# A change to a kernel

A Trainium2 kernel in raw Bass. Each change is traced through the code before it is run; then its result is given, and at the end why.

## The inputs

From the reference program:

~~~python
kernel_name = 'mk_gnn_preln_d1_gnn_r8_b86b4c'
_drawn_inputs = setup_inputs
def setup_inputs(seed: int=0):
    np.random.seed(seed)
    _w = jnp.asarray
    def _rec_inputs():
        import jax
        import jax.numpy as jnp
        _gk = jax.random.key(seed)
        x = -0.000202 + 1 * jax.random.normal(jax.random.fold_in(_gk, 1), (12500, 64), jnp.float32)
        src = jax.random.randint(jax.random.fold_in(_gk, 2), (400000,), 0, 12500, jnp.int32)
        dst = jax.random.randint(jax.random.fold_in(_gk, 3), (400000,), 0, 12500, jnp.int32)
        _o = jnp.argsort(dst, stable=True)
        src = src[_o]
        dst = dst[_o]
        return (x, src, dst)
    x, src, dst = _rec_inputs()
    def _L0_gnn_setup():
        import jax, jax.numpy as jnp
        import numpy as np
        N = 12500
        E = 150000
        D = 64
        L = 3
        key = jax.random.key(seed)
        ks = jax.random.split(key, 8)
        s = 1.0 / np.float32(np.sqrt(D))
        x = jax.random.normal(ks[0], (N, D), jnp.float32)
        edge_index = jax.random.randint(ks[1], (2, E), 0, N, dtype=jnp.int32)
        W1 = jax.random.normal(ks[2], (L, D, D), jnp.float32) * s
        b1 = jnp.zeros((L, D), jnp.float32)
        W2 = jax.random.normal(ks[3], (L, D, D), jnp.float32) * s
        b2 = jnp.zeros((L, D), jnp.float32)
        Wf = jax.random.normal(ks[4], (D, D), jnp.float32) * s
        bf = jnp.zeros((D,), jnp.float32)
        return {'x': x, 'edge_index': edge_index, 'W1': W1, 'b1': b1, 'W2': W2, 'b2': b2, 'Wf': Wf, 'bf': bf}
    _L0_gnn_all = _L0_gnn_setup()
    _L0_gnn_in = {k: v for k, v in _L0_gnn_all.items() if k in ('W1', 'b1', 'W2', 'b2', 'Wf', 'bf')}
    del _L0_gnn_all
    return {'x': x, 'src': src, 'dst': dst, 'L0_gnn_W1': _L0_gnn_in['W1'], 'L0_gnn_b1': _L0_gnn_in['b1'], 'L0_gnn_W2': _L0_gnn_in['W2'], 'L0_gnn_b2': _L0_gnn_in['b2'], 'L0_gnn_Wf': _L0_gnn_in['Wf'], 'L0_gnn_bf': _L0_gnn_in['bf']}
def setup_inputs(seed=0):
    import zlib
    import numpy as np
    out = dict(_drawn_inputs(seed))
    spreads = {'L0_gnn_b1': (0.0, 0.1), 'L0_gnn_b2': (0.0, 0.1), 'L0_gnn_bf': (0.0, 2.0)}
    factors = {'x': 119.276}
    for name, (base, spread) in spreads.items():
        noise = np.random.default_rng([zlib.crc32(name.encode()), seed]).standard_normal(out[name].shape)
        drawn = base * np.exp(spread * noise) if base else spread * noise
        out[name] = jnp.asarray(drawn.astype(out[name].dtype))
    for name, factor in factors.items():
        out[name] = (out[name] * factor).astype(out[name].dtype)
    return out
~~~

## The kernel

This version passes the check below. Parts that the changes do not touch are left out, as marked.

~~~python
from contextlib import ExitStack
import numpy as np
import concourse.bass as bass
# ... lines 4 to 10 stand in the diff
P = 128
N, D, L, E = 12500, 64, 3, 400000
KT = -(-N // P)
# ... lines 14 to 21 stand in the diff
GRAN = 16
ROWS = E // GRAN
FAN = 32
TOP = -(-ROWS // FAN)
LAST_START = ROWS - WIN // GRAN
# ... lines 27 to 34 stand in the diff
ROUND = 12582912.0
BIG = 1 << 24
BATCH = 2
BKEYS = BATCH * TRIO
# ... lines 39 to 53 stand in the diff
LN_SUM_TO_MEAN = 1.0 / D
def gnn_kernel(nc, x, src, dst, W1, b1, W2, b2, Wf, bf, out):
    ctx = ExitStack()
    with ctx:
        def sb(name, shape, dt):
            return ctx.enter_context(nc.sbuf_tensor(name, shape, dt))
# ... lines 60 to 65 left out
        packed_dram = scratch("packed_dram", (E,), I32)
        h0_dram = scratch("h0_dram", (NP, D), F32)
        h_dram = scratch("h_dram", (NP, D), F32)
# ... lines 69 to 75 stand in the diff
        W1s = sb("W1s", [P, L, D], F32)
        W2s = sb("W2s", [D, L, D], F32)
        Wfs = sb("Wfs", [D, D], F32)
        b1s = sb("b1s", [D, L], F32)
        b2s = sb("b2s", [D, L], F32)
        b2row = sb("b2row", [P, L, D], F32)
        bfrow = sb("bfrow", [P, D], F32)
# ... lines 83 to 88 stand in the diff
        node_hi = sb("node_hi", [P, WT], F32)
        cnt = sb("cnt", [P, WT], F32)
        row = sb("row", [P, WT], F32)
        row_i = sb("row_i", [P, WT], I32)
        start_i = sb("start_i", [P, WT], I32)
# ... lines 94 to 107 stand in the diff
            if len(shape) == 2:
                v = v.rearrange("p (a b) -> p a b", a=shape[0])
            if len(shape) == 3:
                v = v.rearrange("p (a b c) -> p a b c", a=shape[0], b=shape[1])
            return v, at + n
        dst_t, at = view(0, [PC], I32, PK)
        src_t, at = view(at, [PC], I32, PK)
        pa, at = view(at, [PC], F32, PK)
        pb, at = view(at, [PC], F32, PK)
        pc, at = view(at, [PC], I32, PK)
        firsts, at = view(at, [ROWS // PK], I32, PK)
        first_i, at = view(at, [TOP], I32, 1)
        first_f, at = view(at, [TOP], F32, 1)
        keys, at = view(0, [4 * WT, KEYS], F16)
        win, end = view(at, [WT, WIN], I32)
        win_row, end = view(end, [WT, WIN], I32)
        win_rowf = win_row.bitcast(F32)
# ... lines 125 to 140 stand in the diff
        V, at = view(at, [SBC], F32, D)
        x_t, at = view(at, [SBT, D], F32)
        out_t, at = view(at, [SBT, D], F32)
        tile_h, at = view(0, [D], F32)
        tile_agg, at = view(at, [D], F32)
        tile_x, at = view(at, [D], F32)
        tile_z, at = view(at, [D], F32)
        tile_hn, at = view(at, [D], F32)
        tile_m, at = view(at, [D], F32)
        zT_g, at = view(at, [P], F32, D)
        uT_g, at = view(at, [P], F32, D)
        hT_g, at = view(at, [P], F32, D)
        vT_g, at = view(at, [P], F32, D)
        e_dst, at = view(at, [1], I32)
        e_src, at = view(at, [1], I32)
        e_to, at = view(at, [1], I32)
        e_srcf, at = view(at, [1], F32)
        e_seen, at = view(at, [1], F32)
        e_msg, at = view(at, [D], F32)
        e_agg, at = view(at, [D], F32)
        e_diag, at = view(at, [P], F32)
# ... lines 162 to 182 stand in the diff
        es = [{n: sem(f"edges_{n}_{l}") for n in (
            "dst_loaded", "src_loaded", "messages", "sums", "vector", "tensor", "added")} for l in range(L)]
        counts_loaded = [sem(f"counts_loaded_{r}") for r in range(RING)]
        counts_stored = [s["counts_stored_0"], s["counts_stored_1"]]
        chain = [0]
        def link(ins, eng):
            chain[0] += 1
            ins.then_inc(s["vector_chain"], 1)
            eng.wait_ge(s["vector_chain"], chain[0])
        passed = {e: sem(f"waits_passed_{e}") for e in ("sync", "scalar", "tensor", "gpsimd")}
        def wait_alone(eng, semaphore, value):
            eng.wait_ge(semaphore, value)
            if not isinstance(value, int):
                eng.sem_inc(passed[{"SP": "sync", "Activation": "scalar", "PE": "tensor", "Pool": "gpsimd"}[eng.engine.name]], 1)
        TILE_SIGNALS = {"tensor": [3] + [6] * (L - 1) + [4], "scalar": [2] + [4] * (L - 1) + [3],
                        "vector": [2] + [3] * (L - 1) + [3], "loaded": [16] + [32] * (L - 1) + [48],
                        "stored": [16] + [32] * (L - 1) + [16]}
        EDGE_CHUNKS = E // P
        def tiles_before(kind, l, t):
            each = TILE_SIGNALS[kind]
            return t * each[l + 1] + KT * sum(each[:l + 1])
        def general(eng, tile, edges):
            eng.wait_ge(s["verdict"], 2)
            fine = eng.value_load(good_i[0:1, 0:1], min_val=0, max_val=1)
            with eng.If(fine < 1):
                for l in range(-1, L):
                    if tile is not None:
                        with eng.Fori(0, KT - 1) as i:
# ... lines 211 to 216 left out
        def _(sp):
# ... lines 218 to 223 left out
            for to, frm in weights:
                if to.ndim == 3 and to.shape[0] == P and frm.ndim == 2:
                    to = to.rearrange("p l d -> p (l d)")
# ... lines 227 to 237 left out
            sp.dma_start(packed_dram.rearrange("(p c) -> p c", p=PK), pc).then_inc(s["packed_stored"], 16)
            sp.wait_ge(s["h0_made"], 1)
# ... lines 240 to 268 stand in the diff
                    if l == L - 1:
                        load_x(i)
# ... lines 271 to 288 stand in the diff
                n = TAIL if isinstance(i, int) else P
                sp.dma_start(tile_h, (h0_dram if l <= 0 else h_dram)[rows, :]).then_inc(gs["loaded"], 16)
                if l >= 0:
                    sp.dma_start(tile_agg, agg_dram[rows, :]).then_inc(gs["loaded"], 16)
                if l == L - 1:
                    sp.dma_start(tile_x[0:n], x[ds(i * P, n), :]).then_inc(gs["loaded"], 16)
                before = tiles_before("vector", l, i)
# ... lines 296 to 304 left out
            def edges(l):
# ... lines 306 to 309 left out
                with sp.Fori(0, EDGE_CHUNKS) as c:
                    sp.dma_start(e_dst, dst[ds(c * P, P)].unsqueeze(1)).then_inc(es[l]["dst_loaded"], 16)
                    sp.dma_start(e_src, src[ds(c * P, P)].unsqueeze(1)).then_inc(es[l]["src_loaded"], 16)
# ... lines 313 to 315 left out
        def _(pool):
            nc.gpsimd.memset(msg[:, KT - 1, :], 0.0).then_inc(s["x_padded"], 1)
            pool.wait_ge(s["x_padded"], 1)
            pool.dma_start(msg[:, 0:KT - 1, :], x[0:(KT - 1) * P, :].rearrange("(k p) d -> p k d", p=P)).then_inc(
# ... lines 320 to 336 stand in the diff
            pool.wait_ge(s["firsts_stored"], 32)
            for t in range(WT):
# ... lines 339 to 347 left out
            pool.wait_ge(s["h0_kept"], -(-KT // 4))
            pool.wait_ge(s["keys_kept"], WT)
# ... lines 350 to 356 stand in the diff
                            [P, KEYS, 2])).then_inc(s["keys_copied"], 1)
                if not first:
                    pool.wait_ge(s["hidden0_done"], i)
                nc.gpsimd.tensor_copy(hS[:], hT[0:D, ds(i * 2 * P, 2 * P)]).then_inc(s["h_copied"], 1)
# ... lines 361 to 363 left out
            for l in range(L):
                pool.wait_ge(s["peak_made"], l + 1)
                nc.gpsimd.partition_all_reduce(scal[:, l, 1:2], scal[:, l, 0:1], P, bass.bass_isa.ReduceOp.max).then_inc(
                    s["peak_shared"], 1)
                if l == L - 1:
# ... lines 369 to 375 stand in the diff
            def edges(l):
                if l == 0:
# ... lines 378 to 391 left out
        def _(dve):
            v = nc.vector
            dve.wait_ge(s["dst_loaded"], 16)
            v.tensor_copy(firsts, dst_t.rearrange("p (c g) -> p c g", g=GRAN)[:, :, 0]).then_inc(s["firsts_made"], 1)
            dve.wait_ge(s["src_loaded"], 16)
# ... lines 397 to 408 stand in the diff
            v.tensor_copy(first_f, first_i).then_inc(s["tops_cast"], 1)
            dve.wait_ge(s["tops_spread"], 1)
            dve.wait_ge(s["packed_stored"], 16)
            half = TOP // 2
# ... lines 413 to 443 left out
            v.tensor_scalar(start_i[:], row[:], float(LAST_START), None, ALU.min).then_inc(s["starts_found"], 1)
            dve.wait_ge(s["windows_gathered"], 16 * WT)
            link(v.tensor_scalar(win_row, win, LO_BITS, None, ALU.arith_shift_right), dve)
            link(v.tensor_scalar(win, win, (1 << LO_BITS) - 1, None, ALU.bitwise_and), dve)
# ... lines 448 to 462 stand in the diff
                    last = v.tensor_copy(trio[OVER:P, :, :, 2], over[OVER:P, :, :, 1])
                last.then_inc(s["keys_kept"], 1)
            dve.wait_ge(s["keys_kept"], WT)
            def hot_tile(i, first):
                def compare_keys(out, width, key):
                    v_shape = [P, BKEYS, width // 2, 2]
                    return v.tensor_tensor(
# ... lines 470 to 502 stand in the diff
                v.tensor_reduce(c[0], peak[:, 0:peaks], AX.X, ALU.max).then_inc(s["peak_made"], 1)
                dve.wait_ge(s["peak_shared"], l + 1)
# ... lines 505 to 508 left out
                v.tensor_scalar(c[5], c[4], 2.0 ** 14, None, ALU.mult).then_inc(s["scale_made"], 1)
                for n in range(SPLIT):
                    t = slice(n * SBT, (n + 1) * SBT)
# ... lines 512 to 561 stand in the diff
            v.tensor_tensor(good_i[:], good[0:1, 2:3], good[0:1, 3:4], ALU.mult).then_inc(s["verdict"], 1)
            def tile(l, i):
                if l == -1 and isinstance(i, int):
                    v.memset(msg[:], 0.0).then_inc(gs["zeros_made"], 1)
# ... lines 566 to 603 left out
        def _(act):
# ... lines 605 to 607 left out
            for n in range(-(-KT // 4)):
                w = min(4, KT - 4 * n) * P
                act.wait_ge(s["h0_turned"], n + 1)
                last = a.copy(hT[0:D, n * 4 * P:n * 4 * P + w], ps[0:D, 2 + n % 2, 0:w])
# ... lines 612 to 626 stand in the diff
                        a.activation(uS[:], ps[0:D, 6, 0:2 * P], ACT.Relu, bias=b1s[:, 0:1]).then_inc(
# ... lines 628 to 631 left out
            def epilogue(l, i):
                g = i + l * SB
                for b in range(SBB):
                    act.wait_ge(s["u_done"], g * SBB + b + 1)
                    a.activation(U[:, b * NB:(b + 1) * NB], ps[0:D, 4 + b % 2, 0:NB], ACT.Relu,
                                 bias=b1s[:, l:l + 1]).then_inc(s["u_kept"], 1)
# ... lines 638 to 646 stand in the diff
                    act.wait_ge(s["v_done"], g * SBB + b + 1)
                    a.activation(V[:, b * NB:(b + 1) * NB], ps[0:D, 4 + b % 2, 0:NB], ACT.Relu,
                                 bias=b1s[:, l + 1:l + 2]).then_inc(s["v_kept"], 1)
            for l in range(L):
                act.wait_ge(s["scale_made"], l + 1)
                if l == 0:
                    act.wait_ge(s["message_kept"], BUILD)
# ... lines 654 to 660 left out
            def tile(l, i):
# ... lines 662 to 665 left out
                if l >= 0:
                    act.wait_ge(gs["tensor"], pe_before + 2)
                    a.activation(uT_g, ps[0:D, 1, 0:P], relu, bias=b1s[:, l:l + 1]).then_inc(gs["scalar"], 1)
                    act.wait_ge(gs["tensor"], pe_before + 3)
                    a.activation(hT_g, ps[0:D, 2, 0:P], plain, bias=b2s[:, l:l + 1]).then_inc(gs["scalar"], 1)
                if l < L - 1:
                    act.wait_ge(gs["tensor"], pe_before + (2 if l == -1 else 5))
                    a.activation(vT_g, ps[0:D, 4, 0:P], relu, bias=b1s[:, l + 1:l + 2]).then_inc(gs["scalar"], 1)
            general(act, tile, None)
# ... lines 675 to 681 stand in the diff
                last = t.matmul(ps[:, j, 0:half], ones[0:1, :], first_f[:, j * half:(j + 1) * half], start=True, stop=True)
            last.then_inc(s["tops_spread"], 1)
            pe.wait_ge(s["h0_made"], 1)
            for n in range(-(-KT // 4)):
                if n >= 2:
                    pe.wait_ge(s["h0_kept"], n - 1)
                for j in range(min(4, KT - 4 * n)):
                    last = t.transpose(ps[0:D, 2 + n % 2, j * P:(j + 1) * P], msg[:, 4 * n + j, :], ident[:])
                last.then_inc(s["h0_turned"], 1)
            pe.wait_ge(s["keys_made"], 1)
            for n in range(WT):
# ... lines 693 to 699 stand in the diff
            pe.wait_ge(s["weights_loaded"], 16 * 8)
# ... lines 701 to 729 stand in the diff
                        for k in range(2):
                            last = t.matmul(ps[:, 7, k * D:(k + 1) * D], uS[:, k * P:(k + 1) * P], W2s[:, 0, :],
                                            start=True, stop=True)
                        last.then_inc(s["message0_done"], 1)
# ... lines 734 to 736 left out
            def mlp_stage(l, i, n):
                g = i + l * SB
                final = l == L - 1
# ... lines 740 to 761 left out
                else:
# ... lines 763 to 766 left out
                    else:
                        frm, weights = V, W2s[:, l + 1, :]
                        pe.wait_ge(s["v_kept"], (g + 1) * SBB)
                    for k in range(7):
                        c = (7 * w + k) * P
                        last = t.matmul(ps[:, 6 + w, k * D:(k + 1) * D], frm[:, c:c + P], weights, start=True, stop=True)
                    last.then_inc(s["m_done"], 1)
# ... lines 774 to 789 stand in the diff
                    if c < CH - 1:
                        last.then_inc(s["counts_used"], 1)
# ... lines 792 to 843 left out
~~~

## The check

Each version is built for the chip and then run in the instruction-level simulator with its race detector on. The run must end, and the outputs must be finite and agree with the reference within bounds. A version can fail by a data race, a semaphore race, a deadlock, NaN or inf, wrong values, a read of memory that it has not written, or a refusal by the build. The simulator fills memory that was never written with NaN and refuses most reads of bytes that still belong to an earlier tile.

## Change 1, to the kernel above

~~~diff
--- before.py
+++ after.py
@@ -4,7 +4,7 @@
 from concourse import mybir
 from concourse.alu_op_type import AluOpType as ALU
 F32, F16, F8 = mybir.dt.float32, mybir.dt.float16, mybir.dt.float8e4
-I32, U8 = mybir.dt.int32, mybir.dt.uint8
+I32, U16, U8 = mybir.dt.int32, mybir.dt.uint16, mybir.dt.uint8
 ACT = mybir.ActivationFunctionType
 AX = mybir.AxisListType
 ds = bass.ds
@@ -14,8 +14,10 @@
 NP = KT * P
 TAIL = N - (KT - 1) * P
 GN = 4
+HALF = NP // 2
+HALF_T = KT // 2
 HI = P // GN
-LO = NP // HI
+LO = HALF // HI
 TG = P // GN
 MAIN, OVER = 128, 64
 WIN = MAIN + OVER
@@ -27,8 +29,10 @@
 WT = -(-KT * TG // P)
 PAIRS = TG // 2
 TRIO = 3
-KEYS = 2 * PAIRS * TRIO
-COUNT_UNIT = 16.0
+KINDS = 3
+KEYS = KINDS * PAIRS * TRIO
+NIBBLE = 16
+COUNT_UNIT = 2.0 ** -9
 LO_BITS = 9
 PK = 100
 PC = E // PK
@@ -39,15 +43,19 @@
 HOTS = 4
 PSLOTS = 3
 BUILD = KT // 2
-IPAIRS = 2 * PAIRS
+TB = PAIRS // BATCH
+IB = 2 * TB
+HIST = 256
 NB = 448
 SBB = 4
 SBC = NB * SBB
+SBH = SBC // 2
 SBT = SBC // P
 SB = NP // SBC
 CK = 7
 CH = KT // CK
 RING = 4
+WIDE = 2
 SLOT_LOADS = [len(range(s, CH, RING)) for s in range(RING)]
 SPLIT = SB
 EPS = 1e-5
@@ -69,7 +77,7 @@
         m_dram = scratch("m_dram", (NP, D), F32)
         agg_dram = scratch("agg_dram", (NP, D), F32)
         counts_rows = counts_dram.rearrange("k g p n -> (k g p n)").rearrange(
-            "(c k r s) -> c r k s", k=CK, r=P, s=NP)
+            "(c k r s) -> c r k s", k=CK, r=P, s=HALF)
         hT = sb("hT", [P, NP], F32)
         msg = sb("msg", [P, KT, D], F32)
         parts = sb("parts", [P, KT, P], F16)
@@ -83,6 +91,7 @@
         ident = sb("ident", [P, P], F32)
         ident16 = sb("ident16", [P, P], F16)
         ones = sb("ones", [P, P], F32)
+        ones16 = sb("ones16", [P, 2], F16)
         iota = sb("iota", [P, LO], F16)
         node_i = sb("node_i", [P, WT], I32)
         node = sb("node", [P, WT], F32)
@@ -94,14 +103,14 @@
         stat = sb("stat", [P, 4, KT], F32)
         peak = sb("peak", [P, BUILD], F32)
         scal = sb("scal", [P, L, 8], F32)
-        finite = sb("finite", [P, SBB * SB], F32)
+        found = sb("found", [P, 2, BUILD], F32)
         good = sb("good", [P, 4], F32)
         good_i = sb("good_i", [1, 1], I32)
         pad_i = sb("pad_i", [1, TOP * FAN - ROWS], I32)
         ARENA = 95232
         arena = sb("arena", [P, ARENA], U8)
         def view(at, shape, dt, rows=P):
-            size = {F32: 4, I32: 4, F16: 2, F8: 1}[dt]
+            size = {F32: 4, I32: 4, F16: 2, U8: 1}[dt]
             n = size * int(np.prod(shape))
             assert at % 4 == 0 and at + n <= ARENA
             v = arena[0:rows, at:at + n].bitcast(dt)
@@ -125,16 +134,19 @@
         fan, end = view(end, [WT, FAN], I32)
         fan_f, _ = view(at, [WT, FAN], F32)
         compare, _ = view(at, [TOP], F32)
-        col_key, end = view(ARENA - 4 * WT * 2 * P, [WT, 2 * P], F16)
+        col_key, end = view(ARENA - 2 * KINDS * WT * 2 * P, [WT, 2 * P], F16)
         row_key, end = view(end, [WT, 2 * P], F16)
+        weight, end = view(end, [WT, 2 * P], F16)
+        assert end <= ARENA
         hot_c, at = view(at, [HOTS, BKEYS, LO], F16)
         hot_r, at = view(at, [HOTS, BKEYS, P], F16)
-        stage, at = view(at, [2 * TG, LO], F8)
-        assert at <= ARENA - 2 * WT * 2 * P
+        hot_w, at = view(at, [HOTS, BKEYS, P], F16)
+        stage, at = view(at, [2 * TG, LO], U8)
         key_now = sb("key_now", [P, 2, KEYS, 2], F16)
         hS = sb("hS", [D, 2 * P], F32)
         uS = sb("uS", [D, 2 * P], F32)
-        ring, at = view(0, [RING, CK * SBC], F8)
+        ring, at = view(0, [RING, CK * SBH], U8)
+        spread, at = view(at, [WIDE, 2, CK * SBH], U8)
         zP, at = view(at, [SBC], F32)
         U, at = view(at, [SBC], F32, D)
         hN, at = view(at, [SBC], F32, D)
@@ -162,21 +174,19 @@
         e_same, at = view(at, [P], F32)
         e_before, at = view(at, [P], F32)
         below, at = view(at, [P], F32)
-        in_key, _ = view(0, [WT, WIN], F32)
-        zero_zP = sb("zero_zP", [P, NB], F32)
         ps = ctx.enter_context(nc.psum_tensor("ps", [P, 8, 512], F32))
         s = {n: sem(n) for n in (
             "dst_loaded", "src_loaded", "x_loaded", "weights_loaded", "constants_made", "pad_made", "x_padded",
             "firsts_made", "firsts_stored", "tops_loaded", "tops_cast", "tops_spread",
             "packed_made", "packed_stored", "rows_found", "fans_gathered", "starts_found", "windows_gathered",
             "vector_chain", "variance_made", "root_made", "h0_made", "h0_stored", "h0_turned", "h0_kept", "h_zeroed",
-            "keys_made", "keys_turned", "keys_kept", "keys_copied", "hots_made", "pair_multiplied", "pair_kept",
+            "keys_made", "keys_turned", "keys_kept", "keys_copied", "rows_made", "hots_made", "batch_multiplied", "batch_kept", "found_kept",
             "counts_stored_0", "counts_stored_1",
             "h_copied", "hidden0_done", "hidden0_kept", "message0_done", "message_kept",
-            "peak_found", "finite_found", "peak_made", "peak_shared", "scale_made", "upper_made", "parts_made",
-            "counts_used", "sums_done", "sums_read", "u_done", "u_kept", "h_done", "h_kept", "h_saved",
+            "peak_found", "peak_made", "peak_shared", "scale_made", "upper_made", "parts_made",
+            "counts_unpacked", "counts_used", "sums_done", "sums_read", "u_done", "u_kept", "h_done", "h_kept", "h_saved",
             "v_done", "v_kept", "m_done", "m_kept", "x_again", "out_done", "out_made", "out_read", "out_stored",
-            "zeros_made", "good_made", "good_shared", "verdict",
+            "good_made", "good_shared", "verdict",
         )}
         gs = {n: sem("general_" + n) for n in (
             "tensor", "scalar", "vector", "loaded", "stored", "zeros_made", "agg_cleared", "below_made")}
@@ -240,29 +250,27 @@
             sp.dma_start(h0_dram.rearrange("(k p) d -> p k d", p=P), msg[:]).then_inc(s["h0_stored"], 16)
             with sp.Fori(0, BUILD) as i:
                 for u in range(2):
-                    wait_alone(sp, s["pair_kept"], i * IPAIRS + (u + 1) * PAIRS)
+                    wait_alone(sp, s["batch_kept"], i * IB + (u + 1) * TB)
                     sp.dma_start(counts_dram[ds(i * 2 + u, 1)].rearrange("k g p n -> p (k g) n"),
-                                 stage[:, u * TG:(u + 1) * TG, :].bitcast(U8)).then_inc(counts_stored[u], 16)
+                                 stage[:, u * TG:(u + 1) * TG, :]).then_inc(counts_stored[u], 16)
             sp.wait_ge(counts_stored[0], 16 * BUILD)
             sp.wait_ge(counts_stored[1], 16 * BUILD)
-            sp.wait_ge(s["verdict"], 1)
             def load_stretch(sbase, l, first):
                 g = sbase + l * SB
                 for c in range(CH):
                     r = c % RING
                     if c >= RING:
-                        wait_alone(sp, s["counts_used"], g * (CH - 1) + (c - RING + 1))
+                        wait_alone(sp, s["counts_unpacked"], g * CH + (c - RING + 1))
                     elif not first:
                         before = max(k for k in range(CH) if k % RING == r)
-                        if before == CH - 1:
-                            wait_alone(sp, s["sums_done"], g * SBB)
-                        else:
-                            wait_alone(sp, s["counts_used"], g * (CH - 1) + (before + 1 - (CH - 1)))
-                    sp.dma_start(ring[:, r, :].rearrange("p (k n) -> p k n", k=CK).bitcast(U8),
-                                 counts_rows[c][:, :, ds(sbase * SBC, SBC)]).then_inc(counts_loaded[r], 16)
+                        wait_alone(sp, s["counts_unpacked"], g * CH + (before + 1 - CH))
+                    sp.dma_start(ring[:, r, :].rearrange("p (k n) -> p k n", k=CK),
+                                 counts_rows[c][:, :, ds(sbase * SBH, SBH)]).then_inc(counts_loaded[r], 16)
             def load_x(sbase):
-                sp.dma_start(x_t, x[ds((sbase - 1) * SBC, SBC), :].rearrange("(k p) d -> p k d", p=P)).then_inc(
-                    s["x_again"], 16)
+                for w in range(2):
+                    sp.dma_start(x_t[:, 7 * w:7 * w + 7, :],
+                                 x[ds((sbase - 1) * SBH + w * HALF, SBH), :].rearrange("(k p) d -> p k d", p=P)).then_inc(
+                        s["x_again"], 16)
             for l in range(L):
                 load_stretch(0, l, l == 0)
                 with sp.Fori(1, SB) as i:
@@ -271,18 +279,22 @@
                     load_stretch(i, l, False)
                     if l == L - 1:
                         wait_alone(sp, s["out_made"], 2 * i)
-                        sp.dma_start(out[ds((i - 1) * SBC, SBC), :].rearrange("(k p) d -> p k d", p=P), out_t).then_inc(
-                            s["out_stored"], 16)
+                        for w in range(2):
+                            sp.dma_start(out[ds((i - 1) * SBH + w * HALF, SBH), :].rearrange("(k p) d -> p k d", p=P),
+                                         out_t[:, 7 * w:7 * w + 7, :]).then_inc(s["out_stored"], 16)
             sp.wait_ge(s["out_made"], 2 * (SB - 1))
-            last = (SB - 1) * SBC
-            sp.dma_start(x_t[:, 0:SBT - 1, :], x[last:last + (SBT - 1) * P, :].rearrange("(k p) d -> p k d", p=P)).then_inc(
-                s["x_again"], 16)
-            sp.dma_start(x_t[0:TAIL, SBT - 1, :], x[last + (SBT - 1) * P:N, :]).then_inc(s["x_again"], 16)
+            last = (SB - 1) * SBH
+            pieces = [(slice(0, 7), last, P), (slice(7, SBT - 1), last + HALF, P), (slice(SBT - 1, SBT), (KT - 1) * P, TAIL)]
+            for t, at, n in pieces:
+                rows = (t.stop - t.start - 1) * P + n
+                sp.dma_start(x_t[0:n, t, :], x[at:at + rows, :].rearrange("(k p) d -> p k d", p=n)).then_inc(
+                    s["x_again"], 16)
             sp.wait_ge(s["out_made"], 2 * SB)
-            sp.dma_start(out[last:last + (SBT - 1) * P, :].rearrange("(k p) d -> p k d", p=P),
-                         out_t[:, 0:SBT - 1, :]).then_inc(s["out_stored"], 16)
-            sp.dma_start(out[last + (SBT - 1) * P:N, :], out_t[0:TAIL, SBT - 1, :]).then_inc(s["out_stored"], 16)
-            sp.wait_ge(s["out_stored"], 16 * (SB + 1))
+            for t, at, n in pieces:
+                rows = (t.stop - t.start - 1) * P + n
+                sp.dma_start(out[at:at + rows, :].rearrange("(k p) d -> p k d", p=n), out_t[0:n, t, :]).then_inc(
+                    s["out_stored"], 16)
+            sp.wait_ge(s["out_stored"], 16 * (2 * (SB - 1) + 3))
             sp.wait_ge(s["h0_stored"], 16)
             def tile(l, i):
                 rows = ds(i * P, P)
@@ -320,17 +332,18 @@
                 s["x_loaded"], 16)
             pool.dma_start(msg[0:TAIL, KT - 1, :], x[(KT - 1) * P:N, :]).then_inc(s["x_loaded"], 16)
             nc.gpsimd.memset(pad_i[:], BIG).then_inc(s["pad_made"], 1)
+            nc.gpsimd.memset(ones16[:], 1.0).then_inc(s["constants_made"], 1)
             nc.gpsimd.memset(ones[:], 1.0).then_inc(s["constants_made"], 1)
             nc.gpsimd.iota(iota[:], pattern=[[1, LO]], base=0, channel_multiplier=0,
                            allow_small_or_imprecise_dtypes=True).then_inc(s["constants_made"], 1)
             nc.gpsimd.iota(node_i[:], pattern=[[GN * P, WT]], base=0, channel_multiplier=GN).then_inc(
                 s["constants_made"], 1)
-            pool.wait_ge(s["constants_made"], 3)
+            pool.wait_ge(s["constants_made"], 4)
             nc.gpsimd.affine_select(out=ident[:], in_=ones[:], compare_op=ALU.is_equal, fill=0.0, base=0,
                                     pattern=[[-1, P]], channel_multiplier=1).then_inc(s["constants_made"], 1)
-            pool.wait_ge(s["constants_made"], 4)
+            pool.wait_ge(s["constants_made"], 5)
             nc.gpsimd.tensor_copy(ident16[:], ident[:]).then_inc(s["constants_made"], 1)
-            pool.wait_ge(s["constants_made"], 5)
+            pool.wait_ge(s["constants_made"], 6)
             nc.gpsimd.memset(hT[D:P, :], 0.0).then_inc(s["h_zeroed"], 1)
             pool.wait_ge(s["h_zeroed"], 1)
             pool.wait_ge(s["rows_found"], 1)
@@ -350,7 +363,7 @@
             def copy_h(i, first):
                 for u in range(2):
                     if not first:
-                        pool.wait_ge(s["hots_made"], (i * 2 + u - 1) * (PAIRS // BATCH))
+                        pool.wait_ge(s["hots_made"], (i * 2 + u - 1) * TB)
                     nc.gpsimd.tensor_copy(
                         key_now[:, u, :, :],
                         keys[:, ds(i * 2 + u, 1), :].rearrange("p a k -> p (a k)").unsqueeze(2).to_broadcast(
@@ -369,7 +382,9 @@
                     break
                 with pool.Fori(0, SB) as i:
                     pool.wait_ge(s["h_kept"], (i + l * SB) * SBB + SBB)
-                    nc.gpsimd.tensor_copy(hT[0:D, ds(i * SBC, SBC)], hN).then_inc(s["h_saved"], 1)
+                    for w in range(2):
+                        nc.gpsimd.tensor_copy(hT[0:D, ds(i * SBH + w * HALF, SBH)], hN[:, w * SBH:(w + 1) * SBH]).then_inc(
+                            s["h_saved"], 1)
             pool.wait_ge(s["good_made"], 1)
             nc.gpsimd.partition_all_reduce(good[:, 2:4], good[:, 0:2], P, bass.bass_isa.ReduceOp.add).then_inc(
                 s["good_shared"], 1)
@@ -397,12 +412,12 @@
             link(v.tensor_scalar(pa, src_t, 1.0 / LO, -0.5 + 1.0 / 1024, ALU.mult, ALU.add), dve)
             link(v.tensor_scalar(pb, pa, ROUND, ROUND, ALU.add, ALU.subtract), dve)
             link(v.scalar_tensor_tensor(pc, pb, -float(LO), src_t, ALU.mult, ALU.add), dve)
-            link(v.scalar_tensor_tensor(src_t, dst_t, float(HI), pb, ALU.mult, ALU.add), dve)
-            v.tensor_scalar(dst_t, src_t, LO_BITS, None, ALU.logical_shift_left).then_inc(s["vector_chain"], 1)
-            chain[0] += 1
-            dve.wait_ge(s["vector_chain"], chain[0])
+            link(v.tensor_scalar(pa, src_t, float(HALF), HI - 0.5, ALU.is_ge, ALU.mult), dve)
+            link(v.tensor_tensor(pb, pb, pa, ALU.subtract), dve)
+            link(v.scalar_tensor_tensor(pa, dst_t, float(HI), pb, ALU.mult, ALU.add), dve)
+            link(v.tensor_scalar(dst_t, pa, float(1 << LO_BITS), None, ALU.mult), dve)
             v.tensor_tensor(pc, dst_t, pc, ALU.bitwise_or).then_inc(s["packed_made"], 1)
-            dve.wait_ge(s["constants_made"], 3)
+            dve.wait_ge(s["constants_made"], 4)
             link(v.tensor_copy(node[:], node_i[:]), dve)
             link(v.tensor_scalar(node_hi[:], node[:], float(HI), None, ALU.mult), dve)
             dve.wait_ge(s["tops_loaded"], 16)
@@ -448,15 +463,19 @@
             link(v.tensor_tensor(win_rowf, win_row, node_hi[:].unsqueeze(2).to_broadcast([P, WT, WIN]),
                                  ALU.subtract), dve)
             link(v.tensor_scalar(row_key[:, :, 0:WIN], win_rowf, float(P), -1.0, ALU.min, ALU.max), dve)
+            link(v.tensor_scalar(win_rowf, win, float(1 << (LO_BITS - 1)), NIBBLE - 1.0, ALU.is_ge, ALU.mult), dve)
+            link(v.tensor_scalar(weight[:, :, 0:WIN], win_rowf, 1.0, None, ALU.add), dve)
+            link(v.tensor_scalar(win, win, (1 << (LO_BITS - 1)) - 1, None, ALU.bitwise_and), dve)
             link(v.tensor_copy(col_key[:, :, 0:WIN], win), dve)
-            link(v.tensor_copy(row_key[:, :, WIN:2 * P], row_key[:, :, MAIN:WIN]), dve)
+            for key in (row_key, weight):
+                link(v.tensor_copy(key[:, :, WIN:2 * P], key[:, :, MAIN:WIN]), dve)
             v.tensor_copy(col_key[:, :, WIN:2 * P], col_key[:, :, MAIN:WIN]).then_inc(s["keys_made"], 1)
             for t in range(WT):
                 dve.wait_ge(s["keys_turned"], t + 1)
                 bank = ps[:, 4 + t % 4, :].bitcast(F16).rearrange("p (a g) -> p a g", a=8)
                 to = keys[:, 4 * t:4 * t + 4, :]
-                for j in range(2):
-                    trio = to[:, :, j * (KEYS // 2):(j + 1) * (KEYS // 2)].rearrange("p k (g n) -> p k g n", n=TRIO)
+                for j in range(KINDS):
+                    trio = to[:, :, j * PAIRS * TRIO:(j + 1) * PAIRS * TRIO].rearrange("p k (g n) -> p k g n", n=TRIO)
                     v.tensor_copy(trio[:, :, :, 0:2], bank[:, 2 * j, :].rearrange("p (k g two) -> p k g two", k=4, two=2))
                     over = bank[:, 2 * j + 1, :].rearrange("p (k g two) -> p k g two", k=4, two=2)
                     v.tensor_copy(trio[0:OVER, :, :, 2], over[0:OVER, :, :, 0])
@@ -470,33 +489,45 @@
                         out.rearrange("p c (m two) -> p c m two", two=2),
                         iota[:, 0:width].rearrange("p (m two) -> p m two", two=2).unsqueeze(1).to_broadcast(v_shape),
                         key.unsqueeze(2).to_broadcast(v_shape), ALU.is_equal)
-                for q in range(0, IPAIRS, BATCH):
-                    u, slot = q // PAIRS, q // BATCH % HOTS
-                    if q % PAIRS == 0:
+                v_shape = [P, BKEYS, P // 2, 2]
+                for q in range(IB):
+                    u, slot = q // TB, q % HOTS
+                    if q % TB == 0:
                         dve.wait_ge(s["keys_copied"], i * 2 + u + 1)
-                    if not first or q >= HOTS * BATCH:
-                        dve.wait_ge(s["pair_multiplied"], i * IPAIRS + q - (HOTS - 1) * BATCH)
-                    k = q % PAIRS * TRIO
-                    compare_keys(hot_r[:, slot, :, :], P, key_now[:, u, k:k + BKEYS, :])
-                    k += KEYS // 2
-                    compare_keys(hot_c[:, slot, :, :], LO, key_now[:, u, k:k + BKEYS, :]).then_inc(s["hots_made"], 1)
-                    if q == 16:
+                    if not first or q >= HOTS:
+                        dve.wait_ge(s["batch_multiplied"], i * IB + q - HOTS + 1)
+                    k = [(n * TB + q % TB) * BKEYS for n in range(KINDS)]
+                    compare_keys(hot_r[:, slot, :, :], P, key_now[:, u, k[0]:k[0] + BKEYS, :]).then_inc(s["rows_made"], 1)
+                    compare_keys(hot_c[:, slot, :, :], LO, key_now[:, u, k[1]:k[1] + BKEYS, :])
+                    dve.wait_ge(s["rows_made"], i * IB + q + 1)
+                    v.tensor_tensor(hot_w[:, slot, :, :].rearrange("p c (m two) -> p c m two", two=2),
+                                    hot_r[:, slot, :, :].rearrange("p c (m two) -> p c m two", two=2),
+                                    key_now[:, u, k[2]:k[2] + BKEYS, :].unsqueeze(2).to_broadcast(v_shape),
+                                    ALU.mult).then_inc(s["hots_made"], 1)
+                    if q == 1 and not first:
+                        count_found(i - 1)
+                    if q == 8:
                         dve.wait_ge(s["message0_done"], i + 1)
                         v.tensor_tensor(msg[:, ds(i * 2, 2), :], ps[:, 7, 0:2 * D].rearrange("p (k d) -> p k d", k=2),
                                         b2row[:, 0:1, :].to_broadcast([P, 2, D]), ALU.add).then_inc(s["message_kept"], 1)
-                    if q == 18:
+                    if q == 9:
                         dve.wait_ge(s["message_kept"], i + 1)
                         v.tensor_reduce(peak[:, ds(i, 1)], msg[:, ds(i * 2, 2), :].rearrange("p k d -> p (k d)"), AX.X,
                                         ALU.max, apply_absolute_value=True).then_inc(s["peak_found"], 1)
+            def count_found(i):
+                dve.wait_ge(s["batch_multiplied"], (i + 1) * IB)
+                rows = ps[:, 7, HIST:HIST + 2 * TG]
+                v.tensor_reduce(found[:, 0, ds(i, 1)], rows, AX.X, ALU.add)
+                v.tensor_reduce(found[:, 1, ds(i, 1)], rows, AX.X, ALU.max).then_inc(s["found_kept"], 1)
             dve.wait_ge(s["h0_stored"], 16)
             hot_tile(0, True)
             with dve.Fori(1, BUILD) as i:
                 hot_tile(i, False)
-            dve.wait_ge(counts_stored[0], 16 * BUILD)
-            dve.wait_ge(counts_stored[1], 16 * BUILD)
-            link(v.tensor_scalar(in_key, row_key[:, :, 0:WIN], 0.0, None, ALU.is_ge), dve)
-            link(v.scalar_tensor_tensor(in_key, row_key[:, :, 0:WIN], P - 1.0, in_key, ALU.is_le, ALU.mult), dve)
-            v.tensor_reduce(good[:, 0:1], in_key, AX.XY, ALU.add).then_inc(s["verdict"], 1)
+            count_found(BUILD - 1)
+            dve.wait_ge(s["found_kept"], BUILD)
+            v.tensor_reduce(good[:, 0:1], found[:, 0, :], AX.X, ALU.add)
+            link(v.tensor_reduce(good[:, 1:2], found[:, 1, :], AX.X, ALU.max), dve)
+            v.tensor_scalar(good[:, 1:2], good[:, 1:2], NIBBLE - 1.0, None, ALU.is_le).then_inc(s["good_made"], 1)
             def scale_and_split(l, peaks):
                 c = [scal[:, l, j:j + 1] for j in range(8)]
                 dve.wait_ge(s["peak_found"], BUILD + l * 2 * SB)
@@ -512,50 +543,69 @@
                     dve.wait_ge(s["upper_made"], l * SPLIT + n + 1)
                     v.scalar_tensor_tensor(parts[:, t, D:P], msg[:, t, :], c[5], parts[:, t, 0:D], ALU.mult,
                                            ALU.subtract).then_inc(s["parts_made"], 1)
-            def epilogue(l, i):
+            def unpack(sbase, l, c, after):
+                g = sbase + l * SB + after
+                dve.wait_ge(counts_loaded[c % RING], (g * SLOT_LOADS[c % RING] + c // RING + 1) * 16)
+                if c >= WIDE:
+                    dve.wait_ge(s["counts_used"], g * (CH - 1) + c - WIDE + 1)
+                elif not (isinstance(g, int) and g == 0):
+                    if c == WIDE - 1:
+                        dve.wait_ge(s["sums_done"], g * SBB)
+                    else:
+                        dve.wait_ge(s["counts_used"], g * (CH - 1))
+                packed = ring[:, c % RING, :].bitcast(U16)
+                v.tensor_scalar(spread[:, c % WIDE, 0, :].bitcast(U16), packed, 0x0F0F, None, ALU.bitwise_and)
+                v.tensor_scalar(spread[:, c % WIDE, 1, :].bitcast(U16), packed, 4, 0x0F0F, ALU.logical_shift_right,
+                                ALU.bitwise_and).then_inc(s["counts_unpacked"], 1)
+            def read_sums(l, i):
                 g = i + l * SB
                 for b in range(SBB):
                     dve.wait_ge(s["sums_done"], g * SBB + b + 1)
                     if l and b == 0:
-                        dve.wait_ge(s["h_saved"], l * SB)
+                        dve.wait_ge(s["h_saved"], 2 * l * SB)
                     cols = slice(b * NB, (b + 1) * NB)
                     v.scalar_tensor_tensor(zP[:, cols], ps[:, b, 0:NB], scal[:, l, 6:7],
-                                           hT[:, ds(i * SBC + b * NB, NB)], ALU.mult, ALU.add).then_inc(s["sums_read"], 1)
-                    if l == 0:
-                        dve.wait_ge(s["sums_read"], g * SBB + b + 1)
-                        v.tensor_scalar(zero_zP[:], zP[:, cols], 0.0, None, ALU.mult).then_inc(s["zeros_made"], 1)
-                        dve.wait_ge(s["zeros_made"], g * SBB + b + 1)
-                        v.tensor_reduce(finite[:, ds(i * SBB + b, 1)], zero_zP[:], AX.X, ALU.add).then_inc(
-                            s["finite_found"], 1)
-                for w in range(2):
-                    bank = ps[:, 6 + w, 0:7 * D].rearrange("p (k d) -> p k d", d=D)
-                    dve.wait_ge(s["m_done"], g * 2 + w + 1)
-                    if l < L - 1:
-                        t = ds(i * SBT + 7 * w, 7)
-                        v.tensor_tensor(msg[:, t, :], bank, b2row[:, l + 1:l + 2, :].to_broadcast([P, 7, D]),
-                                        ALU.add).then_inc(s["m_kept"], 1)
-                        dve.wait_ge(s["m_kept"], g * 2 + w + 1)
-                        v.tensor_reduce(peak[:, ds(i * 2 + w, 1)], msg[:, t, :].rearrange("p k d -> p (k d)"), AX.X,
-                                        ALU.max, apply_absolute_value=True).then_inc(s["peak_found"], 1)
-                    else:
-                        t = slice(7 * w, 7 * w + 7)
-                        if w == 0 and not (isinstance(i, int) and i == 0):
-                            dve.wait_ge(s["out_stored"], 16 * i)
-                        v.tensor_tensor(out_t[:, t, :], bank, bfrow[:].unsqueeze(1).to_broadcast([P, 7, D]),
-                                        ALU.add).then_inc(s["m_kept"], 1)
-                        dve.wait_ge(s["m_kept"], g * 2 + w + 1)
-                        dve.wait_ge(s["x_again"], 16 * i + (32 if isinstance(i, int) and i == SB - 1 else 16))
-                        v.tensor_tensor(out_t[:, t, :], out_t[:, t, :], x_t[:, t, :], ALU.add).then_inc(s["out_made"], 1)
+                                           hT[:, ds(i * SBH + b // 2 * HALF + b % 2 * NB, NB)], ALU.mult,
+                                           ALU.add).then_inc(s["sums_read"], 1)
+            def finish(l, i, w):
+                g = i + l * SB
+                bank = ps[:, 6 + w, 0:7 * D].rearrange("p (k d) -> p k d", d=D)
+                dve.wait_ge(s["m_done"], g * 2 + w + 1)
+                if l < L - 1:
+                    t = ds(i * 7 + w * HALF_T, 7)
+                    v.tensor_tensor(msg[:, t, :], bank, b2row[:, l + 1:l + 2, :].to_broadcast([P, 7, D]),
+                                    ALU.add).then_inc(s["m_kept"], 1)
+                    dve.wait_ge(s["m_kept"], g * 2 + w + 1)
+                    v.tensor_reduce(peak[:, ds(i * 2 + w, 1)], msg[:, t, :].rearrange("p k d -> p (k d)"), AX.X,
+                                    ALU.max, apply_absolute_value=True).then_inc(s["peak_found"], 1)
+                else:
+                    t = slice(7 * w, 7 * w + 7)
+                    if w == 0 and not (isinstance(i, int) and i == 0):
+                        dve.wait_ge(s["out_stored"], 32 * i)
+                    v.tensor_tensor(out_t[:, t, :], bank, bfrow[:].unsqueeze(1).to_broadcast([P, 7, D]),
+                                    ALU.add).then_inc(s["m_kept"], 1)
+                    dve.wait_ge(s["m_kept"], g * 2 + w + 1)
+                    dve.wait_ge(s["x_again"], 32 * i + (48 if isinstance(i, int) and i == SB - 1 else 32))
+                    v.tensor_tensor(out_t[:, t, :], out_t[:, t, :], x_t[:, t, :], ALU.add).then_inc(s["out_made"], 1)
+            def stretch(l, i, first, final):
+                if not first:
+                    read_sums(l, i - 1)
+                for c in range(1, CH):
+                    unpack(i, l, c, 0)
+                    if c in (8, 9) and not first:
+                        finish(l, i - 1, c - 8)
+                if not final:
+                    unpack(i, l, 0, 1)
+            unpack(0, 0, 0, 0)
             for l in range(L):
                 scale_and_split(l, BUILD if l == 0 else 2 * SB)
-                epilogue(l, 0)
+                stretch(l, 0, True, False)
                 with dve.Fori(1, SB - 1) as i:
-                    epilogue(l, i)
-                epilogue(l, SB - 1)
-                if l == 0:
-                    dve.wait_ge(s["finite_found"], SB * SBB)
-                    link(v.tensor_reduce(good[:, 1:2], finite[:], AX.X, ALU.add), dve)
-                    v.tensor_scalar(good[:, 1:2], good[:, 1:2], 0.0, None, ALU.is_equal).then_inc(s["good_made"], 1)
+                    stretch(l, i, False, False)
+                stretch(l, SB - 1, False, l == L - 1)
+                read_sums(l, SB - 1)
+                finish(l, SB - 1, 0)
+                finish(l, SB - 1, 1)
             dve.wait_ge(s["good_shared"], 1)
             link(v.tensor_scalar(good[:, 2:3], good[:, 2:3], float(E), None, ALU.is_equal), dve)
             link(v.tensor_scalar(good[:, 3:4], good[:, 3:4], float(P), None, ALU.is_equal), dve)
@@ -612,15 +662,15 @@
                 last.then_inc(s["h0_kept"], 1)
             act.wait_ge(s["weights_loaded"], 16 * 8)
             def keep_tile(i, first):
-                for q in range(IPAIRS):
-                    u, j, slot = q // PAIRS, q % PAIRS, q % PSLOTS
-                    if j == 0 and not first:
-                        act.wait_ge(counts_stored[u], i * 16)
-                    wait_alone(act, s["pair_multiplied"], i * IPAIRS + q + 1)
-                    g = u * TG + 2 * j
-                    a.activation(stage[:, g:g + 2, :], ps[:, 2 * slot:2 * slot + 2, 0:LO], ACT.Copy, scale=COUNT_UNIT,
-                                 saturate=False).then_inc(s["pair_kept"], 1)
-                    if q == 6:
+                for q in range(IB):
+                    slot = q % PSLOTS
+                    if q % TB == 0 and not first:
+                        act.wait_ge(counts_stored[q // TB], i * 16)
+                    wait_alone(act, s["batch_multiplied"], i * IB + q + 1)
+                    g = q * 2 * BATCH
+                    a.activation(stage[:, g:g + 2 * BATCH, :].rearrange("p (b g) n -> p b (g n)", g=2),
+                                 ps[:, BATCH * slot:BATCH * (slot + 1), 0:2 * LO], ACT.Copy).then_inc(s["batch_kept"], 1)
+                    if q == 3:
                         act.wait_ge(s["hidden0_done"], i + 1)
                         if not first:
                             act.wait_ge(s["message0_done"], i)
@@ -638,9 +688,9 @@
                 for b in range(SBB):
                     act.wait_ge(s["h_done"], g * SBB + b + 1)
                     if b == 0 and l < L - 1 and not (isinstance(i, int) and g == 0):
-                        act.wait_ge(s["h_saved"], g)
+                        act.wait_ge(s["h_saved"], 2 * g)
                     if b == 0 and l == L - 1:
-                        act.wait_ge(s["h_saved"], (L - 1) * SB)
+                        act.wait_ge(s["h_saved"], 2 * (L - 1) * SB)
                     a.activation(hN[:, b * NB:(b + 1) * NB], ps[0:D, 4 + b % 2, 0:NB], ACT.Identity,
                                  bias=b2s[:, l:l + 1]).then_inc(s["h_kept"], 1)
                 for b in range(SBB if l < L - 1 else 0):
@@ -675,7 +725,7 @@
         @block.tensor
         def _(pe):
             t = nc.tensor
-            pe.wait_ge(s["constants_made"], 5)
+            pe.wait_ge(s["constants_made"], 6)
             pe.wait_ge(s["tops_cast"], 1)
             half = TOP // 2
             for j in range(2):
@@ -693,7 +743,7 @@
                 if n >= 4:
                     pe.wait_ge(s["keys_kept"], n - 3)
                 bank = ps[:, 4 + n % 4, :].bitcast(F16).rearrange("p (a g) -> p a g", a=8)
-                for j, key in enumerate((row_key, col_key)):
+                for j, key in enumerate((row_key, col_key, weight)):
                     for k in range(2):
                         last = t.transpose(bank[:, 2 * j + k, :], key[:, n, k * P:(k + 1) * P], ident16[:])
                 last.then_inc(s["keys_turned"], 1)
@@ -701,29 +751,35 @@
             pe.wait_ge(s["h0_kept"], -(-KT // 4))
             pe.wait_ge(s["keys_kept"], WT)
             def multiply_tile(i, first):
-                for q in range(IPAIRS):
-                    hot, base, slot = q // BATCH % HOTS, q % BATCH * TRIO, q % PSLOTS
-                    if q % BATCH == 0:
-                        wait_alone(pe, s["hots_made"], i * (IPAIRS // BATCH) + q // BATCH + 1)
+                for q in range(IB):
+                    hot, slot = q % HOTS, q % PSLOTS
+                    wait_alone(pe, s["hots_made"], i * IB + q + 1)
                     if q >= PSLOTS:
-                        wait_alone(pe, s["pair_kept"], i * IPAIRS + q - PSLOTS + 1)
+                        wait_alone(pe, s["batch_kept"], i * IB + q - PSLOTS + 1)
                     elif not first:
-                        before = max(k for k in range(IPAIRS) if k % PSLOTS == slot)
-                        wait_alone(pe, s["pair_kept"], i * IPAIRS + before + 1 - IPAIRS)
-                    for k in range(2):
-                        prod = ps[:, 2 * slot + k, 0:LO]
+                        before = max(k for k in range(IB) if k % PSLOTS == slot)
+                        wait_alone(pe, s["batch_kept"], i * IB + before + 1 - IB)
+                    if q == 0 and not first:
+                        wait_alone(pe, s["found_kept"], i)
+                    for n in range(2 * BATCH):
+                        pair, k = n // 2, n % 2
                         half = slice(k * OVER, (k + 1) * OVER)
-                        t.matmul(prod, hot_r[:, hot, base + k, :], hot_c[:, hot, base + k, :], start=True, stop=False)
-                        last = t.matmul(prod, hot_r[half, hot, base + 2, :], hot_c[half, hot, base + 2, :], start=False,
-                                        stop=True)
-                    last.then_inc(s["pair_multiplied"], 1)
-                    if q == 4:
+                        main, over = pair * TRIO + k, pair * TRIO + 2
+                        prod = ps[:, BATCH * slot + pair, k * LO:(k + 1) * LO]
+                        t.matmul(prod, hot_w[:, hot, main, :], hot_c[:, hot, main, :], start=True, stop=False)
+                        t.matmul(prod, hot_w[half, hot, over, :], hot_c[half, hot, over, :], start=False, stop=True)
+                        column = HIST + q * 2 * BATCH + n
+                        count = ps[:, 7, column:column + 1]
+                        t.matmul(count, hot_r[:, hot, main, :], ones16[:, 0:1], start=True, stop=False)
+                        last = t.matmul(count, hot_r[half, hot, over, :], ones16[half, 0:1], start=False, stop=True)
+                    last.then_inc(s["batch_multiplied"], 1)
+                    if q == 2:
                         wait_alone(pe, s["h_copied"], i + 1)
                         if not first:
                             wait_alone(pe, s["hidden0_kept"], i)
                         t.matmul(ps[0:D, 6, 0:2 * P], W1s[0:D, 0, :], hS[:], start=True, stop=True).then_inc(
                             s["hidden0_done"], 1)
-                    if q == 12:
+                    if q == 6:
                         wait_alone(pe, s["hidden0_kept"], i + 1)
                         if not first:
                             wait_alone(pe, s["message_kept"], i)
@@ -774,16 +830,15 @@
             def multiply_stretch(l, i, first):
                 g = i + l * SB
                 for c in range(CH):
-                    r = c % RING
-                    wait_alone(pe, counts_loaded[r], (g * SLOT_LOADS[r] + c // RING + 1) * 16)
+                    wait_alone(pe, s["counts_unpacked"], g * CH + c + 1)
                     for k in range(c * CK, (c + 1) * CK):
                         if first and k % SBT == 0:
                             pe.wait_ge(s["parts_made"], l * SPLIT + k // SBT + 1)
                         for b in range(SBB):
                             if k == 0 and not (isinstance(i, int) and g == 0):
                                 wait_alone(pe, s["sums_read"], g * SBB + b + 1 - SBB)
-                            at = (k % CK) * SBC + b * NB
-                            last = t.matmul(ps[:, b, 0:NB], parts[:, k, :], ring[:, r, at:at + NB], start=k == 0,
+                            at = (k % CK) * SBH + b % 2 * NB
+                            last = t.matmul(ps[:, b, 0:NB], parts[:, k, :], spread[:, c % WIDE, b // 2, at:at + NB].bitcast(F8), start=k == 0,
                                             stop=k == KT - 1)
                             if k == KT - 1:
                                 last.then_inc(s["sums_done"], 1)
~~~

### Trace

1. The diff, hunk by hunk.
 - Constants: `HALF`=6272, `LO`=196, `KINDS`=3, `KEYS`=144, `TB`=8, `IB`=16, `HIST`=256, `SBH`=896, `WIDE`=2. `COUNT_UNIT` becomes 2^-9.
 - SBUF: adds `ones16`, `found`, `weight`, `hot_w` and `spread`. `stage` and `ring` become U8. `finite`, `in_key` and `zero_zP` go.
 - Semaphores: adds `rows_made`, `batch_multiplied`, `batch_kept`, `found_kept` and `counts_unpacked`. The pair and finite ones go.
 - SP: drops `sp.wait_ge(s["verdict"], 1)`. Ring loads wait on `counts_unpacked`, and x/out move in halves.
 - Pool: one more constant, and h saved in two copies per stretch.
 - DVE: new packing, weights, a third key kind, `count_found`, `unpack`, and a split epilogue.
 - ACT: whole-batch evacuation to U8.
 - PE: weighted products in banks 0-5, histogram columns in bank 7, and moving data from `spread`.

2. Packing. With `LO`=196, src/196 has fraction at most 195/196=0.9949. Adding -0.499 gives below 0.496, so the rounding yields the floor, at most 63 for src 12499. For src ≥ 6272, `HI - 0.5`=31.5 is subtracted, leaving hi+0.5. The product with 512 gives row*512+256, so bit 8 is the half flag. The operand is below 400001 in steps of 0.5, exact in fp32, and so is the product. Columns stay below 196. Closed.

3. Arena. `keys` takes 100*144*2=28800 bytes. `win` is 28800..48000, `win_row` 48000..67200 and `fan` up to 70400. `col_key` starts at 95232-38400=56832, `row_key` at 69632, `weight` at 82432, ending at 95232. Does `win_row` clash with `col_key`? `col_key` is written from `win` after the linked last read of `win_rowf`, so no. `hot_c` ends at 38208, `hot_r` at 44352, `hot_w` at 50496 and `stage` at 63040. `stage` covers part of `col_key`, but ACT writes it only after `batch_multiplied`, which follows `hots_made`, `keys_kept` and the transposes. `ring` plus `spread` is 25088+25088=50176, the old ring's size. Closed.

4. Values. A cell holds low count + 16*high count, at most 255 with nibbles at most 15. A nibble n read as fp8e4 is n*2^-9 across the subnormals and first binade, matching `COUNT_UNIT`. The use of that constant in lines 505-508 is left out. No fault appears here.

5. Unpack protocol. Unpack c=2 at g waits `counts_used` ≥ 13g+1, chunk 0. c=1 waits `sums_done` ≥ 4g, the end of chunk 13, which used slot 1. c=0 waits 13g, chunk 12, slot 0. SP for c=4 waits `counts_unpacked` ≥ 14g+1, ring slot 0. The order 0, 1..13, next 0 matches PE's `g * CH + c + 1`. Final x: 6*32+48=240, matching six pairs plus three pieces. Out: 16*15 likewise. Closed on the printed lines.

6. Batch slots. PE at q≥3 waits `batch_kept` ≥ 16i+q-2. q=0 of a later tile has before=15, so it waits 16i. ACT reads banks 2*slot and 2*slot+1 and then increments. `key_now` is refilled after `hots_made` reaches (2i+u-1)*8, the last use of that half. Closed.

7. Accumulation in shared banks. Each product group opens with `start=True` and ends with `stop=True` before the next group in its bank, so cleared bits cost nothing. The same holds for the columns of bank 7. Closed for values.

8. Who reads bank 7 while PE writes it? Message: PE at q==6 writes `ps[:, 7, 0:2 * D]` and increments `message0_done`. DVE at q==8 waits only `message0_done` ≥ i+1 and reads `ps[:, 7, 0:2 * D]` on all partitions. Histogram: every batch does `count = ps[:, 7, column:column + 1]` followed by `t.matmul(count, ...)`, on all partitions as well. For i=0, q=7 writes columns 284..287 and q=8 writes 288..291. PE enters q=7 with `hots_made` ≥ 8 and `batch_kept` ≥ 5, and q=8 with `hots_made` ≥ 9 and `batch_kept` ≥ 6. DVE raised `hots_made` to 9 just before its own read.

9. Does anything hold PE off? `message_kept` is waited on by PE only at q==6 of the next tile. `found_kept` is waited on only at q==0. Nothing orders the q=7 or q=8 histogram writes with the read. The columns are disjoint, but the Trainium skill's PSUM page states that a TensorE write and a VectorE read in one bank × quadrant collide even at disjoint columns, raise an error and return wrong data. DVE's release of batch 8 and its read are back to back, so overlap is the ordinary schedule. The old kernel put pairs in banks 0-5 and gave bank 7 to the message alone, so this hazard is new.

10. `count_found` by comparison waits `batch_multiplied` ≥ (i+1)*16, and PE's next histogram write waits `found_kept`. That read of bank 7 is ordered.

11. Verdict. The removed lines include `v.tensor_reduce(good[:, 0:1], in_key, AX.XY, ALU.add).then_inc(s["verdict"], 1)`. The new reduce into `good[:, 0:1]` increments nothing. The only printed increment left is the one on `good_i`. `general` still has `eng.wait_ge(s["verdict"], 2)` and is untouched: the hunk offsets around it agree at +10. Before, the two increments met the 2. Now the count stops at 1, so every engine calling `general`, ACT among them, waits for ever at the end. This is a second fault, certain if the run gets there.

12. Other places. `good_made` now comes after the build, and Pool waits for it after its layers, which is fine. The `ones16` memset is covered by `constants_made` 6 on PE. `hot_w` is read after `hots_made`, and `hot_r` is awaited through `rows_made`.

13. Weighing. The verdict count cannot be met and would hang the run at its tail. The bank 7 conflict between DVE's message read and PE's histogram matmuls arises in the first tile of the build, long before that tail. The stated failure class counts a PSUM bank conflict as a data race. The forecast is the bank conflict first, with the hang as the fallback should the detector compare only bytes.

Verdict before the run: it fails with a data race (chance of passing: 2 in 100).

### Result

The version failed with a data race.

~~~text
PsumBankConflict: PSUM bank conflict (core 0): PE WRITE(ps) and the earlier PE WRITE(ps) both use PSUM bank 0, partitions 0-31, and nothing orders them: the earlier instruction is PE instruction #252 and engine PE is only synchronized with PE instructions through #250. PSUM collision: two Tensor Engine matmuls from different row tiles (stationary operands at SBUF partitions 0 and 64, tiling mode 64x128) write the same PSUM bank quadrant (partitions 0-127 and 0-127) without ordering. The PE array runs different row tiles of one tiling mode concurrently; on trn2 this is NRT error 1004 (PSUM_COLLISION) at 4 or more fp32 columns per matmul and silently wrong sums at 1-2 columns.
Prior Instruction I-4089 :  PE Matmult out=[dt.float32@ps_set:[[4096, 128], [1, 196]]] in=[dt.float16@arena_set+14792:[[47616, 64], [1, 196]], dt.float16@arena_set+22432:[[47616, 64], [1, 128]]] start_tensor_calc=False stop_tensor_calc=True tile_size=(64, 128) tile_position=(0, 0) 
Current Instruction I-4093 :  PE Matmult out=[dt.float32@ps_set+196:[[4096, 128], [1, 196]]] in=[dt.float16@arena_set+3062216:[[47616, 64], [1, 196]], dt.float16@arena_set+3069856:[[47616, 64], [1, 128]]] start_tensor_calc=False stop_tensor_calc=True tile_size=(64, 128) tile_position=(64, 0) 
~~~

## Trying a fix

The message names two K=64 overflow matmuls, from partitions 0 and 64, both writing bank 0: columns 0..195 (k=0), then 196..391 (k=1). `prod = ps[:, BATCH * slot + pair, k * LO:(k + 1) * LO]` set it off; formerly `k` chose the bank. Queue order does not separate row tiles. The `count` overflow matmuls repeat this in bank 7. The repair here gives `k` its own product bank, ACT reading accordingly. No bank is spare for counts, so full-height matmuls with masked ones replace their row tiles. Two faults from the trace are mended too: DVE's message read beside histogram writes (step 9), by a PE wait at q=7, and the missing `verdict` increment (step 11), on the reduce replacing its old carrier, so that the wait for 2 stands.

~~~diff
--- before.py
+++ after.py
@@ -92,5 +92,5 @@
         ident16 = sb("ident16", [P, P], F16)
         ones = sb("ones", [P, P], F32)
-        ones16 = sb("ones16", [P, 2], F16)
+        ones16 = sb("ones16", [P, 3], F16)
         iota = sb("iota", [P, LO], F16)
         node_i = sb("node_i", [P, WT], I32)
@@ -333,5 +333,7 @@
             pool.dma_start(msg[0:TAIL, KT - 1, :], x[(KT - 1) * P:N, :]).then_inc(s["x_loaded"], 16)
             nc.gpsimd.memset(pad_i[:], BIG).then_inc(s["pad_made"], 1)
-            nc.gpsimd.memset(ones16[:], 1.0).then_inc(s["constants_made"], 1)
+            for half, zero, one in ((slice(0, OVER), 0, 1), (slice(OVER, P), 2, 0)):
+                nc.gpsimd.memset(ones16[half, zero:zero + 1], 0.0).then_inc(s["constants_made"], 1)
+                nc.gpsimd.memset(ones16[half, one:one + 2], 1.0).then_inc(s["constants_made"], 1)
             nc.gpsimd.memset(ones[:], 1.0).then_inc(s["constants_made"], 1)
             nc.gpsimd.iota(iota[:], pattern=[[1, LO]], base=0, channel_multiplier=0,
@@ -339,10 +341,10 @@
             nc.gpsimd.iota(node_i[:], pattern=[[GN * P, WT]], base=0, channel_multiplier=GN).then_inc(
                 s["constants_made"], 1)
-            pool.wait_ge(s["constants_made"], 4)
+            pool.wait_ge(s["constants_made"], 7)
             nc.gpsimd.affine_select(out=ident[:], in_=ones[:], compare_op=ALU.is_equal, fill=0.0, base=0,
                                     pattern=[[-1, P]], channel_multiplier=1).then_inc(s["constants_made"], 1)
-            pool.wait_ge(s["constants_made"], 5)
+            pool.wait_ge(s["constants_made"], 8)
             nc.gpsimd.tensor_copy(ident16[:], ident[:]).then_inc(s["constants_made"], 1)
-            pool.wait_ge(s["constants_made"], 6)
+            pool.wait_ge(s["constants_made"], 9)
             nc.gpsimd.memset(hT[D:P, :], 0.0).then_inc(s["h_zeroed"], 1)
             pool.wait_ge(s["h_zeroed"], 1)
@@ -418,5 +420,5 @@
             link(v.tensor_scalar(dst_t, pa, float(1 << LO_BITS), None, ALU.mult), dve)
             v.tensor_tensor(pc, dst_t, pc, ALU.bitwise_or).then_inc(s["packed_made"], 1)
-            dve.wait_ge(s["constants_made"], 4)
+            dve.wait_ge(s["constants_made"], 7)
             link(v.tensor_copy(node[:], node_i[:]), dve)
             link(v.tensor_scalar(node_hi[:], node[:], float(HI), None, ALU.mult), dve)
@@ -526,5 +528,5 @@
             count_found(BUILD - 1)
             dve.wait_ge(s["found_kept"], BUILD)
-            v.tensor_reduce(good[:, 0:1], found[:, 0, :], AX.X, ALU.add)
+            v.tensor_reduce(good[:, 0:1], found[:, 0, :], AX.X, ALU.add).then_inc(s["verdict"], 1)
             link(v.tensor_reduce(good[:, 1:2], found[:, 1, :], AX.X, ALU.max), dve)
             v.tensor_scalar(good[:, 1:2], good[:, 1:2], NIBBLE - 1.0, None, ALU.is_le).then_inc(s["good_made"], 1)
@@ -669,6 +671,7 @@
                     wait_alone(act, s["batch_multiplied"], i * IB + q + 1)
                     g = q * 2 * BATCH
-                    a.activation(stage[:, g:g + 2 * BATCH, :].rearrange("p (b g) n -> p b (g n)", g=2),
-                                 ps[:, BATCH * slot:BATCH * (slot + 1), 0:2 * LO], ACT.Copy).then_inc(s["batch_kept"], 1)
+                    a.activation(stage[:, g:g + 2 * BATCH, :].rearrange("p (b k) n -> p k b n", k=2),
+                                 ps[:, 2 * slot:2 * slot + 2, 0:BATCH * LO].rearrange("p k (b n) -> p k b n", b=BATCH),
+                                 ACT.Copy).then_inc(s["batch_kept"], 1)
                     if q == 3:
                         act.wait_ge(s["hidden0_done"], i + 1)
@@ -726,5 +729,5 @@
         def _(pe):
             t = nc.tensor
-            pe.wait_ge(s["constants_made"], 6)
+            pe.wait_ge(s["constants_made"], 9)
             pe.wait_ge(s["tops_cast"], 1)
             half = TOP // 2
@@ -762,15 +765,17 @@
                     if q == 0 and not first:
                         wait_alone(pe, s["found_kept"], i)
+                    if q == 7:
+                        wait_alone(pe, s["message_kept"], i + 1)
                     for n in range(2 * BATCH):
                         pair, k = n // 2, n % 2
                         half = slice(k * OVER, (k + 1) * OVER)
                         main, over = pair * TRIO + k, pair * TRIO + 2
-                        prod = ps[:, BATCH * slot + pair, k * LO:(k + 1) * LO]
+                        prod = ps[:, 2 * slot + k, pair * LO:(pair + 1) * LO]
                         t.matmul(prod, hot_w[:, hot, main, :], hot_c[:, hot, main, :], start=True, stop=False)
                         t.matmul(prod, hot_w[half, hot, over, :], hot_c[half, hot, over, :], start=False, stop=True)
                         column = HIST + q * 2 * BATCH + n
                         count = ps[:, 7, column:column + 1]
-                        t.matmul(count, hot_r[:, hot, main, :], ones16[:, 0:1], start=True, stop=False)
-                        last = t.matmul(count, hot_r[half, hot, over, :], ones16[half, 0:1], start=False, stop=True)
+                        t.matmul(count, hot_r[:, hot, main, :], ones16[:, 1:2], start=True, stop=False)
+                        last = t.matmul(count, hot_r[:, hot, over, :], ones16[:, 2 - 2 * k:3 - 2 * k], start=False, stop=True)
                     last.then_inc(s["batch_multiplied"], 1)
                     if q == 2:
~~~

Each product bank now sees only one row tile of tiling mode 64x128, and bank 7 no row tile at partition 64. At q=7 PE waits for DVE's read, which needs five finished batches and the message of q=6, so no cycle arises. `constants_made` reaches 7 before the first wait and 9 for PE; `verdict` reaches 2. New risks are ACT's output with three free dimensions and the masks. Left-out lines of the stretch interleave could still hide a deadlock. Chance of passing: 74 in 100.

The patched version failed with a data race.

~~~text
RaceCondition: Serialization hazard (Pool instruction with Q7 core 0 writing SBUF partitions 64-79 then Pool instruction with Q7 core 4 writing SBUF partitions 64-79): the earlier instruction is Pool instruction #12 and engine Pool is only synchronized with Pool instructions through #5 when the current instruction issues; two Q7 cores both reading, or both writing, the same 16 SBUF partitions at the same time can corrupt data and hang the Pool engine (seen on trn2 hardware). Make the Pool engine wait for the earlier instruction's completion before it issues the current one.
Earlier instruction:
I-770 :  PL Memset out=[dt.float16@ones16_set+192:[[3, 64], [1, 2]]] mode=Const constant=15360  update:S[constants_made]++1
Current instruction:
I-771 :  PL Memset out=[dt.float32@ones_set:[[128, 128], [1, 128]]] mode=Const constant=1065353216  update:S[constants_made]++1
~~~

### A second try, on top of the first

The run stops in Pool's setup, before any matmul, so it does not test the first try's repair of the row tiles; its patch fell short by a hazard of its own. The message pairs `nc.gpsimd.memset(ones16[half, one:one + 2], 1.0)` for partitions 64-127, Pool instruction #12, with the following memset of `ones[:]`. Q7 cores are counted from the operand's start partition, so core 0 writes partitions 64-79 in the former and core 4 in the latter. Pool has waited only through #5. Before the loop, the `x_padded` wait covers the full-height `msg` memset, and partitions 0-63 keep their cores. The repair must finish all four mask memsets, `constants_made` at 4, before `ones` starts. The later start at 64, `hT[D:P, :]`, already has waits on both sides.

~~~diff
--- before.py
+++ after.py
@@ -336,4 +336,5 @@
                 nc.gpsimd.memset(ones16[half, zero:zero + 1], 0.0).then_inc(s["constants_made"], 1)
                 nc.gpsimd.memset(ones16[half, one:one + 2], 1.0).then_inc(s["constants_made"], 1)
+            pool.wait_ge(s["constants_made"], 4)
             nc.gpsimd.memset(ones[:], 1.0).then_inc(s["constants_made"], 1)
             nc.gpsimd.iota(iota[:], pattern=[[1, LO]], base=0, channel_multiplier=0,
~~~

Exactly four increments precede the new wait and every later one is issued after it, so the wait can be met and counts nothing else. It places the full-height memset of `ones` after the writes from partition 64. Totals of 7, 8 and 9 stay. The matmul build, ACT's three-dimensional output and the left-out stretch interleaving remain unproven, since the run stopped before them. Chance of passing: 75 in 100.

The patched version passed the check.

The run confirms both repairs together, though not on a chip: the row tiles now keep separate banks, and Pool waits between memsets. The patch cures the fault and keeps the weighted packing. The masks, the q=7 wait and the second `verdict` increment were not tested alone. That wait gives up the overlap of PE's batch 7 with DVE's message read. "No bank is spare for counts" goes too far: columns 392-511 of banks 0-5 are free.

## Why change 1 failed

The rule, stated by the message and by the Trainium skill's PSUM page, is that TensorE writes from different row tiles may not share a bank quadrant at once. The passing kernel was protected by `prod = ps[:, 2 * slot + k, 0:LO]`, one bank per half of the partitions.

For a chip the first matter is unclear. The skill gives error 1004 or wrong sums for such writes, but the printed loop issues two `count` matmuls and a full 128-row product between the named pair. The run does not show whether the two row tiles would still overlap on a chip across those.

The trace in hindsight. The trace reached the outcome by a wrong cause. Steps 8 and 9 decided it, on DVE's message read against histogram writes in bank 7. That hazard is likely real but was not run by itself, and the patched version lacks it, since PE waits for `message_kept` at q=7.

The forecast of step 13 did not come about: "The forecast is the bank conflict first" meant bank 7, while the first is PE against PE in bank 0, in batch 0. Step 7 tested only cleared bits and never the row tiles of `half`.

Step 11's missing second `verdict` increment stands in the code of change 1, and no run reached it alone. The patched version puts it back. The recounted arena bytes, ring counts and batch waits hold. Step 4 set left-out lines aside; the patched version passes with them as they are.

To carry over. When a change packs matmul outputs that had separate PSUM banks into one, list each operand's start partition and contraction height, and check that no two different row tiles of one tiling mode write one bank quadrant ordered only by the TensorE queue.
